# A change to a kernel

A Trainium2 kernel in raw Bass. Each change is traced through the code before it is run; then its result is given, and at the end why.

## The inputs

The reference program's inputs, by name, type and shape:

~~~text
L0_attn_x: float32 [4, 256, 256]
L0_attn_Wq: float32 [256, 256]
L0_attn_Wkv_down: float32 [64, 256]
L0_attn_Wk_up: float32 [256, 64]
L0_attn_Wv_up: float32 [256, 64]
L0_attn_Wo: float32 [256, 256]
L0_ffn_w_fc: float32 [1024, 256]
L0_ffn_w_proj: float32 [256, 1024]
~~~

## The kernel

This version passes the check below. Parts that the changes do not touch are left out, as marked.

~~~python
import concourse.bass as bass
from concourse import mybir
from contextlib import ExitStack
B, T, C, L, H, F = 4, 256, 256, 64, 16, 1024
HD = C // H
P = 128
WINDOW, SINK = 64, 4
TT_ = T // P
CC = C // P
FC = F // P
G = 4
NT = H // G
BLK = 64
LN_EPS, FFN_EPS = 1e-5, 1e-6
BIAS_ROWS = BLK + 2 * H + SINK
MASKED = -(2.0 ** 100)
NORM = 2.0 ** 8
KV_SCALE = 2.0 ** -6
# ... lines 19 to 21 left out
def layer_kernel(nc, x, wq, wkv, wku, wvu, wo, wfc, wproj, c_idf, c_idb, c_mask0, c_mask1,
# ... lines 23 to 29 left out
    with ctx:
        def sb(name, shape, dt):
            return ctx.enter_context(nc.sbuf_tensor(name, shape, dt))
        def sem(name):
            return ctx.enter_context(nc.semaphore(name))
# ... lines 35 to 40 left out
        msink = sb("msink", [P, H * SINK], bf16)
        bias = sb("bias", [BIAS_ROWS, 2 * H + 1, P], bf16)
        mov = sb("mov", [BIAS_ROWS, T], bf16)
        gmask = sb("gmask", [P, G], fp32)
        vsmask = sb("vsmask", [2 * H * SINK, H // 2], fp32)
# ... lines 46 to 56 left out
        wkT = sb("wkT", [P, 2, 2, H // 2, 2, HD], fp16)
# ... lines 58 to 97 left out
        xlT = sb("xlT", [P, 3, TT_, CC, P], fp16)
        lat = sb("lat", [P, T], fp16)
        latS = sb("latS", [P, H, SINK], fp16)
        QH = sb("QH", [P, 2, 2, T], fp16)
        QL = sb("QL", [P, 2, 2, T], fp16)
        KH = sb("KH", [P, 2, NT, T], fp16)
        KL = sb("KL", [P, 2, NT, T], fp16)
        BDH = sb("BDH", [P, 2, H * SINK], fp16)
        BDL = sb("BDL", [P, 2, H * SINK], fp16)
        V = sb("V", [P, 2, 3, H // 2, 3, HD], fp32)
        pair_ones = sb("pair_ones", [P, 3, HD], fp32)
        vs = sb("vs", [2 * H * SINK, H // 2, HD], fp32)
        vsones = sb("vsones", [2 * H * SINK, H // 2, HD], fp32)
        mx = sb("mx", [P, TT_, H], fp32)
        smx = sb("smx", [P, TT_, H], fp32)
        mm = sb("mm", [P, TT_, H], fp32)
        mhl = sb("mhl", [P, TT_, 2, H], bf16)
        E = sb("E", [P, G, NT, T], fp32)
        ES = sb("ES", [2 * H * SINK, T], fp32)
        rden = sb("rden", [P, CC, T], fp32)
        y = sb("y", [P, CC, T], fp32)
        yhT = sb("yhT", [P, CC, T], fp16)
        ylT = sb("ylT", [P, CC, T], fp16)
# ... lines 121 to 138 left out
        aux = ctx.enter_context(nc.psum_tensor("aux", [P, 512], fp32))
        acc = ctx.enter_context(nc.psum_tensor("acc", [P, 512], fp32))
        ps_wq, ps_wkv = ring[2][:, 1, :], aux[:, T:T + CC * L]
# ... lines 142 to 152 left out
        w_abs = [sem(f"w_abs{n}") for n in range(2)]; w_tot = sem("w_tot"); means = sem("means"); w_thr = sem("w_thr"); w_sign = [sem(f"w_sign{n}") for n in range(2)]; w_tern = sem("w_tern")
# ... lines 154 to 157 left out
        lath_ok = stage("lath_ok", 2); latl_ok = stage("latl_ok", 2); qh_ok = stage("qh_ok", 1); q_ok = stage("q_ok", 1)
# ... lines 159 to 165 left out
        pv = stage("pv", CC); rden_ok = stage("rden_ok", CC); y_ok = stage("y_ok", CC)
# ... lines 167 to 172 left out
        def wait(eng, st, b, k=None):
            s, per = st
            v = b * per + (per if k is None else k)
            if v > 0:
                eng.wait_ge(s, v)
        def lat_bank(f):
            return slot("lat", f)[:, 0, 0:T] if f > 1 else aux[:, 0:T]
        x_v = x.rearrange("b (i p) c -> b p i c", p=P)
        out_v = out.rearrange("b (i p) c -> b p i c", p=P)
        def projection_slots(f):
            return [("f_q", f, 0, [(q_ok, f, 1)]), ("f_k", f, 0, [(kl_ok, f, 1)]),
                    ("f_v", f, 0, [(v_ok, f, 1), (vs_ok, f, 1), (red1s, f, 1)])]
        def maxima_slot(f, r):
            return [("f_p1", f, r, [(red1, f, r + 1)])]
        def score_slots(b, rounds):
            return [("p2", b, r, [(ex, b, r + 1)]) for r in rounds]
        def fc_slot(a, i):
            return [("fc", a, i, [(gelu, a, i + 1)])]
        ORDER = [("f_tr", 0, 0, [])] + projection_slots(0)
        for r in range(4):
            ORDER += maxima_slot(0, r)
        for b in range(B):
            f, a = b + 1, b - 1
            second = [("F2", a, 0, [(ffn_ok, a, TT_)])]
# ... lines 197 to 210 stand in the diff
                ORDER += [("F2", b, 0, [])]
        AT = {(name, b, i): n for n, (name, b, i, _) in enumerate(ORDER)}
        def slot(name, b, i=0):
            return ring[(AT[(name, b, i)] + 2) % 3]
        block = ctx.enter_context(nc.Block())
        @block.sync
        def _(sp):
# ... lines 218 to 229 left out
            for dst, src in ((mov, c_mov), (bias, c_bias), (vsones, c_vsones)):
# ... lines 231 to 251 left out
            for b in range(B):
# ... lines 253 to 262 left out
                if b + 2 < B:
                    rows_turned(b + 2)
                if b == B - 1:
# ... lines 266 to 273 left out
            for i in range(TT_):
                sp.wait_ge(last_ok, i + 1)
                sp.dma_start(out_v[B - 1][:, i, :], ob[:, i, :]).then_inc(last_out, 16)
            wait(sp, st_out, B - 2)
            sp.wait_ge(last_out, 16 * TT_)
        @block.gpsimd
        def _(pool):
# ... lines 281 to 284 left out
            for part, v in ((wkT[:], 0.0), (wvT[:, 1], 0.0), (pair_ones[:, 0:3:2], 1.0), (pair_ones[:, 1], 0.0), (spark[:, 0:1], 0.0),
                            (V[:].rearrange("p b j m s d -> p (b j m) s d")[:, :, 1, :], 0.0)):
                nc.gpsimd.memset(part, v).then_inc(memsets, 1)
            pool.wait_ge(memsets, N_SET)
            def norms(k, part):
                pool.wait_ge(bounds, k + 1)
                nc.gpsimd.tensor_tensor(rsq[:, part], sq[:, part], neghalf[:, part], ALU.pow).then_inc(rsqs, 1)
                pool.wait_ge(rsqs, k + 1)
                nc.gpsimd.tensor_tensor(root[:, part], sq[:, part], rsq[:, part], ALU.mult).then_inc(roots, 1)
# ... lines 294 to 342 left out
            for b in range(B):
                if b + 1 < B:
# ... lines 345 to 347 left out
                if b + 2 < B:
# ... lines 349 to 352 left out
                if b == B - 2:
                    first_scale(B - 1)
# ... lines 355 to 357 left out
            hidden_means(B - 1)
            second_scale(B - 1)
        @block.scalar
        def _(act):
# ... lines 362 to 364 left out
            for n, w in enumerate((wq_r, wkv_r, wku_r, wvu_r, wo_r)):
# ... lines 366 to 380 left out
            def up_weights():
# ... lines 382 to 384 left out
                for e in range(2):
                    nc.scalar.activation(wkT[:, 0, e, :, e, :], ps_wku.rearrange("p (m e d) -> p m e d", e=2, d=HD)[:, :, e, :],
# ... lines 387 to 402 left out
            def hidden(b, i):
                wait(act, fc, b, i + 1)
                if i == 0:
                    wait(act, a1_ok, b)
                    wait(act, glo_ok, b - 2)
                    wait(act, varh, b - 2)
                    wait(act, mean_h, b - 2)
                nc.scalar.activation(gl[:, b % 2, i, :], flat(slot("fc", b, i)), ACT.Gelu, scale=a1[:, b % 2, i:i + 1],
                                     accum_out=hsum[:, b % 2, i:i + 1]).then_inc(gelu[0], 1)
# ... lines 412 to 418 left out
            def first_rows_high():
                act.wait_ge(tr_x, 1)
                nc.scalar.activation(xhT[:, 0], slot("f_tr", 0)[:, 0, :].rearrange("p (i c n) -> p i c n", i=TT_, c=CC), ACT.Copy).then_inc(xh_0, 1)
# ... lines 422 to 425 left out
            def hidden_high(b, i):
                wait(act, gelu, b, i + 1)
                if b == 0:
                    act.wait_ge(means, 2)
                wait(act, gT_ok[i], b - 1)
                nc.scalar.activation(gh[:, i, :], gl[:, b % 2, i, :], ACT.Copy, scale=gam_r[:, 0:1]).then_inc(gh_ok[0], 1)
            def sink_exponentials(b):
# ... lines 433 to 435 left out
                wait(act, pv, b - 1)
                nc.scalar.activation(ES[:], aux[:, 0:T], ACT.Exp, scale=un[:, 0:1]).then_inc(exs[0], 1)
            def exponentials(b, r):
                tp, gp = divmod(r, 2)
                wait(act, s2, b, r + 1)
                if r == 0:
                    wait(act, pv, b - 1)
                nc.scalar.activation(E[:, 2 * gp:2 * gp + 2, 2 * tp:2 * tp + 2, :].rearrange("p g t q -> p g (t q)"), slot("p2", b, r)[:],
                                     ACT.Exp, scale=un[:, 0:1]).then_inc(ex[0], 1)
            def latents_high(f):
# ... lines 446 to 448 left out
                nc.scalar.activation(latS[:], lat_bank(f)[:, 0:SINK].unsqueeze(1).to_broadcast([P, H, SINK]),
                                     ACT.Copy).then_inc(lath_ok[0], 1)
            def queries_high(f):
                wait(act, mm_q, f)
                wait(act, q_ok, f - 2)
                nc.scalar.activation(flat(QH[:, f % 2]), slot("f_q", f)[:, 0, :], ACT.Copy).then_inc(qh_ok[0], 1)
            def keys_high(f):
                wait(act, mm_k, f)
                wait(act, s2, f - 2)
                nc.scalar.activation(flat(KH[:, f % 2]), flat(slot("f_k", f)), ACT.Copy, scale=KV_SCALE).then_inc(kh_ok[0], 1)
            def values_moved(f):
                wait(act, mm_v, f)
                wait(act, pv, f - 2)
                nc.scalar.activation(V[:, f % 2].rearrange("p j m s d -> p (j m) s d")[:, :, 0:3:2, :], flat(slot("f_v", f))[:, 0:3 * C]
                                     .rearrange("p (m s d) -> p m s d", s=2, d=HD), ACT.Copy, scale=KV_SCALE).then_inc(v_ok[0], 1)
            def attended_high(b, c):
                wait(act, y_ok, b, c + 1)
                if c == 0:
                    wait(act, mm_wo, b - 1)
                nc.scalar.activation(yhT[:, c, :], y[:, c, :], ACT.Copy).then_inc(yh_ok[0], 1)
            def ffn_scaled(b, i):
                wait(act, pr, b)
                wait(act, a2_ok, b)
                if i == 0:
                    wait(act, xa_ok, b - 1)
                src = acc[:, i * C:(i + 1) * C] if b == 1 else slot("F2", b)[:, i, 0:C]
                nc.scalar.activation(ffn[:, i, :], src, ACT.Copy, scale=a2[:, i:i + 1]).then_inc(ffn_ok[0], 1)
            def attended(b):
                wait(act, mm_wo, b)
                wait(act, o_ok, b - 1)
                nc.scalar.activation(att[:], acc[:].rearrange("p (i c) -> p i c", i=TT_), ACT.Copy, scale=un[:, 1:2]).then_inc(att_ok[0], 1)
# ... lines 480 to 497 left out
            weight_magnitudes(0)
            weight_signs(1, 0, 4)
            weight_magnitudes(1)
            for b in range(B):
                f, a = b + 1, b - 1
                if b + 2 < B:
                    next_rows(b + 2)
# ... lines 505 to 514 stand in the diff
                exponentials(b, 0)
                if b == 0:
                    latents_high(1)
                exponentials(b, 1)
                if b == 0:
                    queries_high(1)
                elif f < B:
                    keys_high(f)
                    hidden_squares(a, 0)
                    hidden_squares(a, 1)
                else:
                    hidden_high(b, 0)
                    hidden_high(b, 1)
                if b == 2:
                    ffn_scaled(a, 0)
                    ffn_scaled(a, 1)
                exponentials(b, 2)
                exponentials(b, 3)
                if b == 1:
                    rows_high(b + 2)
                if b == 1 or f == B:
                    ffn_scaled(a, 0)
                    ffn_scaled(a, 1)
                if f == B:
                    hidden_squares(b, 0)
                    hidden_squares(b, 1)
                if f < B:
                    if b == 0:
                        keys_high(1)
# ... lines 544 to 556 stand in the diff
                    attended_high(b, 0)
                    attended_high(b, 1)
        @block.vector
        def _(dve):
            pro = [0]
            def did_pro(ins):
                pro[0] += 1
                ins.then_inc(dve_pro, 1)
            def settle_pro():
                dve.wait_ge(dve_pro, pro[0])
            def squared_norms(k, part):
                dve.wait_ge(w_sqtot, k + 1)
                nc.vector.tensor_scalar(sq[:, part], acc[:, 0:10].rearrange("p (a c) -> p a c", a=5)[:, part, 0], LEAST, None, ALU.max).then_inc(bounds, 1)
            def scale_factors(k, part):
                dve.wait_ge(rsqs, k + 1)
                nc.vector.tensor_scalar(sc[:, part], rsq[:, part], NORM, None, ALU.mult).then_inc(scales, 1)
            def undo_factors():
                dve.wait_ge(roots, 2)
                did_pro(nc.vector.tensor_scalar(rr[:, 0:1], root[:, 0:1], root[:, 2:3], 1.0 / (NORM ** 2 * HD ** 0.5), ALU.mult, ALU.mult))
                did_pro(nc.vector.tensor_scalar(rr[:, 1:2], root[:, 4:5], root[:, 3:4], NORM ** -2, ALU.mult, ALU.mult))
                settle_pro()
                nc.vector.tensor_scalar(un[:], rr[:], root[:, 1:2], 1.0 / (NORM * KV_SCALE), ALU.mult, ALU.mult).then_inc(undo, 1)
# ... lines 579 to 588 left out
            def key_weights_low():
                dve.wait_ge(scales, 2)
                dve.wait_ge(memsets, N_SET)
                for e in range(2):
                    low(4, 2, wkT[0:L, 1, e, :, e, :], ps_wku[0:L].rearrange("p (m e d) -> p m e d", e=2, d=HD)[:, :, e, :], wkT[0:L, 0, e, :, e, :])
# ... lines 594 to 597 left out
            def weight_means(n):
                at = slice(n, n + 1)
                dve.wait_ge(w_tot, n + 1)
                did_pro(nc.vector.tensor_reduce(out=gsum[:, at], in_=acc[:, n * N_SUM:(n + 1) * N_SUM], axis=AX.X, op=ALU.add))
# ... lines 602 to 607 left out
                nc.vector.tensor_scalar(pthr[:, at], thr[:, at], 0.5, None, ALU.mult).then_inc(w_thr, 1)
# ... lines 609 to 613 left out
            def first_ternary():
                dve.wait_ge(w_abs[0], N_SUM)
                dve.wait_ge(w_thr, 1)
                nc.vector.scalar_tensor_tensor(out=tern[:, 0], in0=flat(wfc_r), scalar=pthr[:, 0:1], in1=signs[:, 0],
                                               op0=ALU.is_gt, op1=ALU.mult).then_inc(w_tern, 1)
            def second_ternary(c):
                dve.wait_ge(w_abs[1], N_SUM)
                dve.wait_ge(w_thr, 2)
# ... lines 622 to 652 left out
            def first_rows_low():
                dve.wait_ge(xh_0, 1)
                nc.vector.tensor_tensor(xlT[:, 0], slot("f_tr", 0)[:, 0, :].rearrange("p (i c n) -> p i c n", i=TT_, c=CC), xhT[:, 0], ALU.subtract).then_inc(xl_0, 1)
# ... lines 656 to 660 left out
            def latents_low(f):
                wait(dve, lath_ok, f)
                nc.vector.tensor_tensor(lat[L:P], lat_bank(f)[L:P], lat[L:P], ALU.subtract).then_inc(latl_ok[0], 1)
                nc.vector.tensor_tensor(latS[L:P], lat_bank(f)[L:P, 0:SINK].unsqueeze(1).to_broadcast([L, H, SINK]), latS[L:P], ALU.subtract).then_inc(latl_ok[0], 1)
            def queries(f):
                wait(dve, qh_ok, f)
                nc.vector.tensor_tensor(flat(QL[:, f % 2]), slot("f_q", f)[:, 0, :], flat(QH[:, f % 2]), ALU.subtract).then_inc(q_ok[0], 1)
            def keys_low(f):
                wait(dve, kh_ok, f)
                nc.vector.scalar_tensor_tensor(out=flat(KL[:, f % 2]), in0=flat(slot("f_k", f)), scalar=KV_SCALE,
                                               in1=flat(KH[:, f % 2]), op0=ALU.mult, op1=ALU.subtract).then_inc(kl_ok[0], 1)
            def sink_keys(f, low_half):
                st, done = (kl_ok, bdl_ok) if low_half else (kh_ok, bdh_ok)
                wait(dve, st, f)
                src = (KL if low_half else KH)[:, f % 2]
                for u in range(2):
                    o = (BDL if low_half else BDH)[:, u, 2 * u * SINK:]
                    o = bass.AP(o.tensor, o.offset, [o.ap[0], [SINK, 2], [NT * SINK, G], [1, SINK]])
                    nc.vector.tensor_tensor(o, src[:, 2 * u:2 * u + 2, 0:SINK].unsqueeze(2).to_broadcast([P, 2, G, SINK]),
                                            gmask[:].unsqueeze(1).unsqueeze(3).to_broadcast([P, 2, G, SINK]), ALU.mult).then_inc(done[0], 1)
            def sink_values(f):
                wait(dve, v_ok, f)
                wait(dve, pv, f - 1, 1)
                nc.vector.scalar_tensor_tensor(out=vs[:], in0=slot("f_v", f)[:, 1, C:C + P].rearrange("p (h d) -> p h d", d=HD), scalar=KV_SCALE,
                                               in1=vsmask[:].unsqueeze(2).to_broadcast([P, H // 2, HD]), op0=ALU.mult, op1=ALU.mult).then_inc(vs_ok[0], 1)
            def sink_row_maxima(f):
                wait(dve, v_ok, f)
                nc.vector.tensor_reduce(out=flat(smx), in_=slot("f_v", f)[:, 1, 512 - TT_ * H * SINK:512].rearrange("p (h s) -> p h s", s=SINK),
                                        axis=AX.X, op=ALU.max).then_inc(red1s[0], 1)
            def maxima(f, r):
                wait(dve, s1, f, r + 1)
                i, gp = divmod(r, 2)
                nc.vector.tensor_reduce(out=mx[:, i, 8 * gp:8 * gp + 8], in_=slot("f_p1", f, r)[:].rearrange("p a (t k) -> p (a t) k", t=NT),
                                        axis=AX.X, op=ALU.max).then_inc(red1[0], 1)
            def row_maxima(f):
# ... lines 696 to 704 left out
            def maxima_moved(b):
                wait(dve, mT, b)
                wait(dve, s2, b - 1)
                nc.vector.tensor_copy(mov[BLK:BLK + 2 * H, :], aux[BLK:BLK + 2 * H, 0:T // 2].bitcast(bf16)).then_inc(mT_ok[0], 1)
            def hidden_low(b, i):
                wait(dve, gh_ok, b, i + 1)
                wait(dve, gT_ok[i], b - 1)
                nc.vector.scalar_tensor_tensor(out=glo[:, i, :], in0=gl[:, b % 2, i, :], scalar=gam_r[:, 0:1],
# ... lines 713 to 719 stand in the diff
                    wait(dve, yl_ok, b - 1)
                    wait(dve, yh_ok, b - 1)
                nc.vector.tensor_tensor(y[:, c, :], o[:, 0:T], rden[:, c, :], ALU.mult).then_inc(y_ok[0], 1)
            def attended_low(b, c):
                wait(dve, yh_ok, b, c + 1)
                if c == 0:
                    wait(dve, mm_wo, b - 1)
                nc.vector.tensor_tensor(ylT[:, c, :], y[:, c, :], yhT[:, c, :], ALU.subtract).then_inc(yl_ok[0], 1)
            def last_sum(b, i):
# ... lines 729 to 732 left out
                nc.vector.scalar_tensor_tensor(out=xff[:, i, :], in0=slot("F2", b)[:, i, 0:C], scalar=a2[:, i:i + 1],
                                               in1=xres[:, i, :], op0=ALU.mult, op1=ALU.add).then_inc(last_xa, 1)
            def last_result(b, i):
# ... lines 736 to 738 left out
                nc.vector.scalar_tensor_tensor(out=ob[:, i, :], in0=(aux, acc)[i][:, 0:C], scalar=un[:, 1:2],
# ... lines 740 to 761 left out
            sink_row_maxima(0)
            maxima(0, 1)
            maxima(0, 2)
            maxima(0, 3)
            row_maxima(0)
            sink_keys(0, True)
            dve.wait_ge(ld_const, N_CONST)
# ... lines 769 to 777 stand in the diff
                    weight_means(0)
                    first_ternary()
                    weight_means(1)
                    row_stats(2)
                    latents_low(1)
                    queries(1)
                    row_norm(2)
                elif b == 1:
# ... lines 786 to 793 left out
                elif b == 2:
# ... lines 795 to 797 left out
                    hidden_low(1, 1)
                if f < B:
                    sink_keys(f, False)
                    keys_low(f)
                    sink_keys(f, True)
                    if b == 0:
                        rows_low(2)
# ... lines 805 to 821 stand in the diff
                    normalised(b, 0)
                    normalised(b, 1)
                    attended_low(b, 0)
                    attended_low(b, 1)
                    for i in range(TT_):
                        last_sum(b, i)
                    for i in range(TT_):
                        last_result(b, i)
        @block.tensor
        def _(pe):
# ... lines 832 to 834 left out
            def take(name, b, i=0):
                n = taken[0]
                taken[0] += 1
                assert ORDER[n][:3] == (name, b, i), (ORDER[n][:3], name, b, i)
                if n >= 3:
                    for st, at, k in ORDER[n - 3][3]:
# ... lines 841 to 850 left out
            def weights_in():
# ... lines 852 to 857 left out
                for c in range(CC):
                    last = nc.tensor.transpose(ps_wkv[:, c * L:(c + 1) * L], wkv_r[:, c * P:(c + 1) * P], idf[0:L, 0:L])
                last.then_inc(w_tr, 1)
                weight_norms(0, UPPER)
                for n, (w, dst) in enumerate(((wku_r, ps_wku), (wvu_r, ps_wvu))):
                    pe.wait_ge(ld_w[2 + n], 32)
                    for h in range(CC):
                        last = nc.tensor.transpose(dst[:, h * P:(h + 1) * P], w[:, h].rearrange("p d l -> p (d l)"), idf[:])
                last.then_inc(w_tr, 1)
            def output_weights_in():
                pe.wait_ge(ld_w[4], 16)
                for c in range(CC):
                    for h in range(CC):
                        last = nc.tensor.transpose(ps_wo[:, c * C + h * P:c * C + (h + 1) * P], wo_r[:, h, c * P:(c + 1) * P], idf[:])
                last.then_inc(w_tr, 1)
            def weight_norms(k, part):
                pe.wait_ge(w_sq, part.stop)
                if k:
                    pe.wait_ge(bounds, k)
                nc.tensor.matmul(acc[:, 2 * part.start:2 * part.stop], ones[:], flat(wsq[:, part]), start=True, stop=True).then_inc(w_sqtot, 1)
            def weight_totals(n):
                pe.wait_ge(w_abs[n], N_SUM)
                pe.wait_ge(bounds, 2)
                if n:
                    pe.wait_ge(w_thr, n)
                nc.tensor.matmul(acc[:, n * N_SUM:(n + 1) * N_SUM], ones[:], wsum[:, n, :], start=True, stop=True).then_inc(w_tot, 1)
            def transposed_rows():
                s = take("f_tr", 0)
                for i in range(TT_):
                    wait(pe, xn_ok, 0, i + 1)
                    for c in range(CC):
                        last = nc.tensor.transpose(s[:, 0, i * C + c * P:i * C + (c + 1) * P], xn[:, i, c * P:(c + 1) * P], idf[:])
                last.then_inc(tr_x, 1)
            def latents(f):
# ... lines 892 to 898 left out
                o = take("lat", f)[:, 0, 0:T] if f > 1 else aux[:, 0:T]
                for n, (x_half, w_half) in enumerate(HALVES):
                    for c in range(CC):
                        last = nc.tensor.matmul(o.rearrange("p (i n) -> p i n", i=TT_), wkvT[:, w_half, c].rearrange("p d l -> p (d l)"), (xhT, xlT)[x_half][:, f % 3, :, c, :],
                                                start=(n == 0 and c == 0), stop=(n == 2 and c == CC - 1))
                last.then_inc(mm_lat[0], 1)
            def q_products(f, tiles=(0, 1)):
                if f == 0:
                    pe.wait_ge(w_ev, 2)
                s = take("f_q", f) if 0 in tiles else slot("f_q", f)
                for u in tiles:
                    for n, (x_half, w_half) in enumerate(((0, 0), (1, 0), (0, 1))):
                        if f == 0 and u == 0 and w_half:
                            pe.wait_ge(w_lo, 3)
                        for c in range(CC):
                            last = nc.tensor.matmul(s[:, 0, u * T:(u + 1) * T].rearrange("p (i n) -> p i n", i=TT_),
                                                    wqT[:, w_half, c, u * P:(u + 1) * P], (xhT, xlT)[x_half][:, f % 3, :, c, :],
                                                    start=(n == 0 and c == 0), stop=(n == 2 and c == CC - 1), skip_group_check=True)
                if 1 in tiles:
                    last.then_inc(mm_q[0], 1)
            def k_products(f):
                wait(pe, lath_ok, f)
                wait(pe, latl_ok, f)
# ... lines 922 to 925 left out
                for t in range(NT):
                    if f == 0 and t == 2:
                        pe.wait_ge(w_lo, N_V)
                    for w_half in range(2):
                        last = nc.tensor.matmul(s[:, t // 2, (t % 2) * T:(t % 2 + 1) * T],
                                                wkT[:, w_half, t % 2, t // 2 * G:t // 2 * G + G].rearrange("p g e d -> p (g e d)"), lat[:],
                                                start=(w_half == 0), stop=(w_half == 1), skip_group_check=True)
                last.then_inc(mm_k[0], 1)
            def v_products(f):
                s = take("f_v", f)
                for j in range(3):
                    for w_half in range(2):
                        last = nc.tensor.matmul(s[:, j // 2, (j % 2) * C:(j % 2 + 1) * C], lat[:, BLK * j:BLK * j + P],
                                                wvT[:, w_half], start=(w_half == 0), stop=(w_half == 1), skip_group_check=True)
                for w_half in range(2):
                    for d in range(2):
                        nc.tensor.matmul(s[BLK * d:BLK * d + BLK, 1, C:C + P], latS[:].rearrange("p h s -> p (h s)"), wvT[:, w_half, d * P:(d + 1) * P],
                                         start=(w_half == 0), stop=(w_half == 1), skip_group_check=True)
                sink_maxima(f, s[:, 1, 512 - TT_ * H * SINK:512]).then_inc(mm_v[0], 1)
            def sink_maxima(f, o):
# ... lines 946 to 949 left out
                nc.tensor.matmul(o[:, 0:H * SINK], idb[:], msink[:], start=True, stop=False, skip_group_check=True)
                for i in range(TT_):
                    for u in range(2):
                        last = nc.tensor.matmul(o[:, i * H * SINK:(i + 1) * H * SINK], QH[:, f % 2, u, i * P:(i + 1) * P], BDH[:, u, :],
                                                start=False, stop=(u == 1), skip_group_check=True)
                return last
            def window_maxima(f, r):
# ... lines 957 to 961 left out
                for a in range(2):
                    nc.tensor.matmul(s[:, a, :].rearrange("p (t k) -> p t k", t=NT), idb[:],
                                     (mask0, mask1)[i][:].unsqueeze(1).to_broadcast([P, NT, P]), start=True, stop=False, skip_group_check=True)
                for t in range(NT):
                    for q0, n, k0 in (((0, P, 0),), ((P, BLK, BLK), (P + BLK, BLK, P)))[i]:
                        for a in range(2):
                            g = 32 * (2 * gp + a)
                            last = nc.tensor.matmul(s[q0 % P:q0 % P + n, a, P * t:P * t + P], QH[g:g + 32, f % 2, t // 2, q0:q0 + n], KH[g:g + 32, f % 2, t, k0:k0 + P],
                                                    start=False, stop=True, skip_group_check=True)
                last.then_inc(s1[0], 1)
            def window_maxima_paired(f, i):
                pair = []
                for r in (2 * i, 2 * i + 1):
                    s = take("f_p1", f, r)
                    pair.append(s)
                    for a in range(2):
                        nc.tensor.matmul(s[:, a, :].rearrange("p (t k) -> p t k", t=NT), idb[:],
                                         (mask0, mask1)[i][:].unsqueeze(1).to_broadcast([P, NT, P]), start=True, stop=False, skip_group_check=True)
                for t in range(NT):
                    for q0, n, k0 in (((0, P, 0),), ((P, BLK, BLK), (P + BLK, BLK, P)))[i]:
                        for g in range(G):
                            last = nc.tensor.matmul(pair[g // 2][q0 % P:q0 % P + n, g % 2, P * t:P * t + P], QH[32 * g:32 * g + 32, f % 2, t // 2, q0:q0 + n],
                                                    KH[32 * g:32 * g + 32, f % 2, t, k0:k0 + P], start=False, stop=True, skip_group_check=True)
                last.then_inc(s1[0], 2)
            def fc_tile(b, i):
                pe.wait_ge(fcT_ok, 16)
                s = take("fc", b, i)
                for n in range(2):
                    for m, (c, src) in enumerate([(c, src) for src in (xhT, xlT) for c in range(CC)]):
                        last = nc.tensor.matmul(s[:, n, :].rearrange("p (k n) -> p k n", n=P), src[:, b % 3, i, c, :], fcT[:, 4 * n:4 * n + 4, c, :],
                                                start=(m == 0), stop=(m == 2 * CC - 1))
# ... lines 993 to 999 stand in the diff
                    last = nc.tensor.transpose(aux[BLK:BLK + 2 * H, 0:T // 2].bitcast(bf16)[:, i * P:(i + 1) * P],
                                               mhl[:, i].rearrange("p a h -> p (a h)"), idb[:])
                last.then_inc(mT[0], 1)
            def sink_scores(b):
                wait(pe, mT_ok, b)
                wait(pe, q_ok, b)
                wait(pe, bdl_ok, b)
                if b == 0:
                    pe.wait_ge(ld_const, N_CONST)
                n = H * SINK
                for d in range(2):
                    nc.tensor.matmul(aux[d * n:(d + 1) * n, 0:T], bias[:, 2 * H, 0:n], mov[:], start=True, stop=False, skip_group_check=True)
                for u in range(2):
                    for K, q in ((BDH, QH), (BDH, QL), (BDL, QH)):
                        for d in range(2):
                            last = nc.tensor.matmul(aux[d * n:(d + 1) * n, 0:T], K[:, u, :], q[:, b % 2, u, :], start=False,
                                                    stop=(u == 1 and K is BDL), skip_group_check=True)
                last.then_inc(s2s[0], 1)
            def window_scores_paired(b, tp):
                pair = []
                for gp in range(2):
                    s = take("p2", b, 2 * tp + gp)
                    pair.append(s)
                    for j in range(2):
                        for a in range(2):
                            hm = NT * (2 * gp + a) + 2 * tp + j
                            nc.tensor.matmul(s[:, a, T * j:T * j + BLK], bias[:, hm, :], mov[:, 0:BLK],
                                             start=(j == 0), stop=False, skip_group_check=True)
                            nc.tensor.matmul(s[:, a, T * j + BLK:T * j + T], bias[:, H + hm, :], mov[:, BLK:T],
                                             start=False, stop=False, skip_group_check=True)
                for j in range(2):
                    t = 2 * tp + j
                    for q0, n, k0 in ((0, P, 0), (P, BLK, BLK), (P + BLK, BLK, P)):
                        for K, q in ((KH, QH), (KH, QL), (KL, QH)):
                            for g in range(G):
                                last = nc.tensor.matmul(pair[g // 2][:, g % 2, T * j + q0:T * j + q0 + n], K[32 * g:32 * g + 32, b % 2, t, k0:k0 + P],
                                                        q[32 * g:32 * g + 32, b % 2, t // 2, q0:q0 + n], start=False, stop=True, skip_group_check=True)
                last.then_inc(s2[0], 2)
            def second_product(b, i, o):
                wait(pe, gT_ok[i], b)
                pe.wait_ge(prT_ok, 16)
                if b == 1 and i == 0:
                    wait(pe, att_ok, b)
                for k in range(FC):
                    for src in (ghT, gloT):
                        last = nc.tensor.matmul(o.rearrange("p (c n) -> p c n", n=P), src[:, i, k, :], prT[:, :, k, :],
                                                start=((i == 0 or b != 1) and k == 0 and src is ghT),
                                                stop=(k == FC - 1 and src is gloT), skip_group_check=True)
                last.then_inc(pr[0], 1)
# ... lines 1049 to 1074 stand in the diff
                wait(pe, yh_ok, b)
                wait(pe, yl_ok, b)
                for j in range(TT_):
                    for n, (y_half, w_half) in enumerate(HALVES):
                        for c in range(CC):
                            last = nc.tensor.matmul(acc[:, j * C:(j + 1) * C], (yhT, ylT)[y_half][:, c, j * P:(j + 1) * P], woT[:, w_half, c, :],
                                                    start=(n == 0 and c == 0), stop=(n == 2 and c == CC - 1), skip_group_check=True)
                last.then_inc(mm_wo[0], 1)
            def last_output_product(b):
                for c in range(CC):
                    wait(pe, yh_ok, b, c + 1)
                    wait(pe, yl_ok, b, c + 1)
                    if c == 0:
                        wait(pe, y_ok, b)
                    for j, o in enumerate((aux, acc)):
                        for n, (y_half, w_half) in enumerate(HALVES):
                            last = nc.tensor.matmul(o[:, 0:C], (yhT, ylT)[y_half][:, c, j * P:(j + 1) * P], woT[:, w_half, c, :],
                                                    start=(n == 0 and c == 0), stop=(n == 2 and c == CC - 1), skip_group_check=True)
                        if c == CC - 1:
                            last.then_inc(mm_last, 1)
# ... lines 1095 to 1101 left out
            q_products(0)
            k_products(0)
            v_products(0)
            for r in range(4):
                window_maxima(0, r)
                kept_busy(2, aux)
            weight_totals(0)
            kept_busy(4, aux)
            for b in range(B):
# ... lines 1111 to 1121 stand in the diff
                    latents(1)
                    q_products(1)
                    window_scores_paired(0, 1)
                    k_products(1)
                else:
                    window_scores_paired(b, 0)
                    if f < B:
                        k_products(f)
                    if b == 2:
                        second_product(1, 0, acc[:, 0:C])
                        second_product(1, 1, acc[:, C:2 * C])
                    if f == B:
                        bank = take("F2", a)
                        for i in range(TT_):
# ... lines 1136 to 1156 stand in the diff
                    last_bank = take("F2", b)
                    for i in range(TT_):
                        second_product(b, i, last_bank[:, i, 0:C])
                    last_output_product(b)
def shape_constants():
    import numpy as np
    def bf16_bits(a):
        return (np.ascontiguousarray(a, np.float32).view(np.uint32) >> 16).astype(np.uint16)
# ... lines 1165 to 1167 left out
    q, j = np.arange(T)[:, None], np.arange(T)[None, :]
# ... lines 1169 to 1173 left out
    sink = np.where(np.arange(SINK)[None, :] <= q - WINDOW, 0.0, MASKED)
    k["c_msink"] = bf16_bits(np.tile(sink[0:P], (1, H)))
    bias = np.zeros((BIAS_ROWS, 2 * H + 1, P), np.float32)
    for hm in range(H):
# ... lines 1178 to 1181 left out
        bias[BLK + hm, 2 * H, hm * SINK:(hm + 1) * SINK] = 1.0
        bias[BLK + H + hm, 2 * H, hm * SINK:(hm + 1) * SINK] = 1.0
        for s in range(SINK):
            bias[BLK + 2 * H + s, 2 * H, hm * SINK + s] = MASKED
    k["c_bias"] = bf16_bits(bias)
    mov = np.zeros((BIAS_ROWS, T), np.float32)
    mov[0:BLK] = np.tile(np.eye(BLK), (1, T // BLK))
    mov[BLK + 2 * H:] = (sink != 0).T
# ... lines 1190 to 1192 left out
    hm = np.arange(H * SINK) // SINK
    own = (8 * (hm % NT // 2) + 2 * (hm // NT) + hm % 2)[:, None] == np.arange(H)[None, :]
    k["c_vsmask"] = np.concatenate([own[:, 0:H // 2], own[:, H // 2:]]).astype(np.float32)
    k["c_vsones"] = np.repeat(k["c_vsmask"][:, :, None], HD, 2)
# ... lines 1197 to 1199 left out
def kernel(**inputs):
# ... lines 1201 to 1209 left out
    args.append(nc.dram_tensor("out_0", (B, T, C), mybir.dt.float32, kind="ExternalOutput").ap())
# ... lines 1211 to 1213 left out
~~~

## The check

Each version is built for the chip and then run in the instruction-level simulator with its race detector on. The run must end, and the outputs must be finite and agree with the reference within bounds. A version can fail by a data race, a semaphore race, a deadlock, NaN or inf, wrong values, a read of memory that it has not written, or a refusal by the build. The simulator fills memory that was never written with NaN and refuses most reads of bytes that still belong to an earlier tile.

## Change 1, to the kernel above

~~~diff
--- before.py
+++ after.py
@@ -197,14 +197,14 @@
             if 0 < b and f < B:
                 q_slot, k_slot, v_slot = projection_slots(f)
                 ORDER += [("lat", f, 0, [(latl_ok, f, 2)]), q_slot] + score_slots(b, (0, 1)) + [k_slot] + score_slots(b, (2, 3))
-                ORDER += (second if b == 1 else []) + [v_slot]
+                ORDER += [v_slot]
             elif b == 0:
                 q_slot, *other_slots = projection_slots(f)
                 ORDER += score_slots(b, (0, 1)) + [q_slot] + score_slots(b, (2, 3)) + other_slots
             else:
                 ORDER += score_slots(b, (0, 1)) + second + score_slots(b, (2, 3))
             if f < B:
-                ORDER += maxima_slot(f, 0) + maxima_slot(f, 1)
+                ORDER += maxima_slot(f, 0) + maxima_slot(f, 1) + (second if b == 1 else [])
                 ORDER += fc_slot(b, 0) + maxima_slot(f, 2) + maxima_slot(f, 3) + fc_slot(b, 1)
                 ORDER += fc_slot(f, 0) + fc_slot(f, 1) if f == B - 1 else []
             else:
@@ -505,10 +505,14 @@
                 if 0 < b and f < B:
                     latents_high(f)
                     queries_high(f)
+                    attended_high(a, 1)
+                if f == B:
+                    attended(a)
                 if b:
-                    attended(a)
                     table_ahead(a, ACT.Exp)
                 sink_exponentials(b)
+                if 0 < b and f < B:
+                    attended(a)
                 if f == B:
                     hidden_squares(a, 0)
                     hidden_squares(a, 1)
@@ -544,13 +548,13 @@
                         rows_high(2)
                     values_moved(f)
                     table_ahead(b, ACT.Gelu)
+                    hidden(b, 0)
+                    hidden_high(b, 0)
                     attended_high(b, 0)
-                    hidden(b, 0)
-                    attended_high(b, 1)
-                    hidden_high(b, 0)
                     hidden(b, 1)
                     hidden_high(b, 1)
                     if f == B - 1:
+                        attended_high(b, 1)
                         hidden(f, 0)
                         hidden(f, 1)
                 else:
@@ -713,7 +717,7 @@
                                                in1=gh[:, i, :], op0=ALU.mult, op1=ALU.subtract).then_inc(glo_ok[0], 1)
             def normalised(b, c):
                 wait(dve, pv, b, c + 1)
-                o = (acc, aux)[c]
+                o = (aux, acc)[c]
                 nc.vector.reciprocal(rden[:, c, :], o[:, T:2 * T]).then_inc(rden_ok[0], 1)
                 wait(dve, rden_ok, b, c + 1)
                 if c == 0:
@@ -769,9 +773,15 @@
             for b in range(B):
                 f, a = b + 1, b - 1
                 if f == B:
+                    attended_low(a, 0)
+                    attended_low(a, 1)
                     hidden_low(a, 0)
+                maxima_moved(b)
+                if f == B:
                     hidden_low(a, 1)
-                maxima_moved(b)
+                elif b:
+                    attended_low(a, 0)
+                    attended_low(a, 1)
                 if b == 0:
                     rows_low(1)
                     undo_factors()
@@ -805,17 +815,15 @@
                     if b == 1:
                         row_norm(3)
                         rows_low(3)
-                    normalised(b, 0)
                     sink_values(f)
                     sink_row_maxima(f)
                     maxima(f, 0)
                     maxima(f, 1)
-                    normalised(b, 1)
-                    attended_low(b, 0)
-                    attended_low(b, 1)
+                    normalised(b, 0)
                     maxima(f, 2)
                     maxima(f, 3)
                     row_maxima(f)
+                    normalised(b, 1)
                 else:
                     hidden_low(b, 0)
                     hidden_low(b, 1)
@@ -993,7 +1001,7 @@
                 last.then_inc(fc[0], 1)
             def maxima_transposed(b):
                 wait(pe, m_ok, b)
-                wait(pe, y_ok, b - 1)
+                wait(pe, y_ok, b - 1, 1)
                 if b == 0:
                     wait(pe, latl_ok, 0)
                 for i in range(TT_):
@@ -1049,26 +1057,29 @@
             def values(b, c):
                 n = H * SINK
                 wait(pe, ex, b, 2 * c + 2)
+                o = (aux, acc)[c]
                 if c == 0:
                     wait(pe, vs_ok, b)
                     wait(pe, v_ok, b)
                     wait(pe, exs, b)
+                    if b == 0:
+                        wait(pe, latl_ok, 1)
+                else:
                     wait(pe, att_ok, b - 1)
                     if b == 2:
                         wait(pe, ffn_ok, 1)
-                    if b + 1 < B:
-                        wait(pe, latl_ok, b + 1)
-                    for part, w in enumerate((vs, vsones)):
-                        for d, o in enumerate((acc, aux)):
-                            nc.tensor.matmul(o[:, part * T:(part + 1) * T], w[d * n:(d + 1) * n].rearrange("p h d -> p (h d)"), ES[d * n:(d + 1) * n],
-                                             start=(part == 0), stop=False, skip_group_check=True)
+                    if b == 0:
+                        pe.wait_ge(w_thr, 2)
+                for part, w in enumerate((vs, vsones)):
+                    nc.tensor.matmul(o[:, part * T:(part + 1) * T], w[c * n:(c + 1) * n].rearrange("p h d -> p (h d)"), ES[c * n:(c + 1) * n],
+                                     start=(part == 0), stop=False, skip_group_check=True)
                 for s in range(2):
                     for q0, m, j in ((0, P, 0), (P, BLK, 1), (P + BLK, BLK, 2)):
                         for part in range(2):
                             for k in range(4):
                                 t, g = 2 * c + s, k
                                 w = pair_ones[:, s:s + 2, :] if part else V[:, b % 2, j, 4 * c + k, s:s + 2, :]
-                                last = nc.tensor.matmul((acc, aux)[c][32 * k:32 * k + 32, part * T + q0:part * T + q0 + m], w.rearrange("p a d -> p (a d)"),
+                                last = nc.tensor.matmul(o[32 * k:32 * k + 32, part * T + q0:part * T + q0 + m], w.rearrange("p a d -> p (a d)"),
                                                         E[:, g, t, q0:q0 + m], start=False, stop=True, skip_group_check=True)
                 last.then_inc(pv[0], 1)
             def output_product(b):
@@ -1111,11 +1122,13 @@
                 f, a = b + 1, b - 1
                 if 0 < b and f < B:
                     latents(f)
-                    q_products(f, (0,))
+                    q_products(f)
+                if f == B:
+                    output_product(a)
                 maxima_transposed(b)
+                sink_scores(b)
                 if 0 < b and f < B:
-                    q_products(f, (1,))
-                sink_scores(b)
+                    output_product(a)
                 if b == 0:
                     window_scores_paired(0, 0)
                     weight_totals(1)
@@ -1136,21 +1149,20 @@
                             second_product(a, i, bank[:, i, 0:C])
                     window_scores_paired(b, 1)
                 if f < B:
+                    v_products(f)
+                    window_maxima_paired(f, 0)
                     values(b, 0)
                     if b == 1:
                         bank = take("F2", 0)
                         for i in range(TT_):
                             second_product(0, i, bank[:, i, 0:C])
-                    v_products(f)
-                    window_maxima_paired(f, 0)
-                    values(b, 1)
                     fc_tile(b, 0)
                     window_maxima_paired(f, 1)
                     fc_tile(b, 1)
+                    values(b, 1)
                     if f == B - 1:
                         fc_tile(f, 0)
                         fc_tile(f, 1)
-                    output_product(b)
                 else:
                     values(b, 0)
                     values(b, 1)
~~~

### Trace

1. Hunks in order.
- H1: ring `ORDER`; `("F2",0)` moves behind `f_v`, `f_p1` 0 and 1 at b=1.
- H2, H3 (ScalarE): `attended_high(a,1)` moves to the head of the next trip; `attended(a)` moves behind `sink_exponentials(b)` for b=1,2; for b=2 `attended_high(2,1)` stays in its trip. Touches `yh_ok`, `att_ok`, `acc`.
- H4: `normalised` reads `(aux, acc)[c]`.
- H5, H6 (VectorE): `attended_low(a,·)` moves to the next trip; `normalised(b,0)` and `(b,1)` move later.
- H7: `maxima_transposed` waits `y_ok` 2(b-1)+1, no longer 2b.
- H8: `values`: c=0 writes `aux`, c=1 writes `acc`; the seed matmuls split per c; waits regrouped; the `latl_ok(b+1)` wait kept for b=0 only.
- H9, H10 (TensorE): `output_product(a)` moves to the next trip; `values` and F2 move later.

2. Ring order. With slot index (n+2)%3 and `take` waiting on entry n-3, trip b=1 takes lat2, q2, p2 0,1, k2, p2 2,3, v2, p1 0,1, F2, fc0, p1 2,3, fc1. The TensorE loop takes them in that order, so the assert holds. Can a release wait on later TensorE work? F2 waits `red1s(2)`, `vs_ok(2)`, `v_ok(2)`; `sink_values(2)` needs `pv` 3, given by `values(1,0)`, issued just before the F2 take. Closed there.

3. Who consumes F2(0)? `ORDER` releases it on `ffn_ok(0)` = 2, taken by p1 round 3 at b=1. ScalarE at b=1 runs `ffn_scaled(0,0)`, `ffn_scaled(0,1)` after `exponentials(1,3)` and before `values_moved(2)`. `ffn_scaled` has `wait(act, pr, b)`, so it needs both `second_product(0,i)`.

4. Where is `second_product(0,·)` now on TensorE? After `v_products(2)`, `window_maxima_paired(2,0)`, `values(1,0)`, and `take("F2",0)`. That take waits on entry n-3 = `f_v(2)`, whose list holds `(v_ok, 2, 1)`, value 3. `v_ok` reaches 3 only in `values_moved(2)` on ScalarE. Is `values_moved(2)` ahead of `ffn_scaled(0,·)` in the ScalarE program? The printed loop reads:
```
if b == 1 or f == B:
    ffn_scaled(a, 0)
    ffn_scaled(a, 1)
...
if f < B:
    ... values_moved(f)
```
At b=1, a=0, f=2: `ffn_scaled(0,0)` comes first and waits `pr` ≥ 0·per+per. `values_moved(2)` comes after it.

5. Can `pr` be met by another increment? `pr` is incremented only by `last.then_inc(pr[0], 1)` in `second_product`. The TensorE calls in order: `second_product(0,i)` at b=1, `second_product(1,i)` at b=2, `(2,i)` and `(3,i)` at b=3. The first of all is `second_product(0,0)`, behind `take("F2",0)`. The definition of stage `pr` is left out; `wait` with k=None gives v = per, and any per ≥ 1 gives v > 0, so the wait is emitted. `pr` is 0 until F2(0) is taken.

6. Does `take` really wait on those entries? Printed: `if n >= 3: for st, at, k in ORDER[n - 3][3]:`; the body is left out. The list entries are (stage, batch, count), the arguments of `wait`. Which entry is n-3 for F2? New order: …, p2(1,3), `f_v`(2) at n-3, `f_p1`(2,0) at n-2, `f_p1`(2,1) at n-1, F2 at n. So F2(0) shares the ring slot of `f_v(2)` and inherits its three releases. In the old order F2 stood at n with k2 at n-3 (`kl_ok(2)`), which `keys_high(2)` on ScalarE feeds before `ffn_scaled`; that is why the old order had no cycle.

7. The cycle, set out with numbers:
- TensorE: `take("F2",0)` waits `v_ok` ≥ 3 (`v_ok` per 1 follows from one increment per `values_moved`; f=2 gives 2·1+1).
- ScalarE: `v_ok` goes to 3 in `values_moved(2)`, behind `ffn_scaled(0,0)` in one program.
- ScalarE: `ffn_scaled(0,0)` waits on `pr`, raised only after the take.
The Trainium skill, "PSUM — Partial Sum Buffer", states that the ScalarE queue is strict FIFO, so `values_moved(2)` cannot pass the waiting instruction.

8. Does TensorE stop even earlier in the same cycle? `values(1,0)` waits `vs_ok(1)`, `v_ok(1)`, `exs(1)`, all from earlier work, so it runs. On VectorE `sink_values(2)` begins with `wait(dve, v_ok, f)`, value 3, and blocks as well; `sink_row_maxima(2)` likewise. All three releases of the F2 slot hang on `values_moved(2)`. Step 2's closure of `vs_ok(2)` looked only at `pv` and is corrected here: its `v_ok` wait is never met.

9. Is a race met before that point? Trip b=0 and the head of b=1.
- `values(0,0)` writes all of `aux`. Earlier readers: `latents_low(1)` (wait `latl_ok(1)` kept, which follows `lath_ok(1)`), `sink_exponentials(0)` (`exs`), `maxima_moved(0)` (`mT_ok` in `sink_scores`). Each has its wait.
- `values(0,1)` writes `acc`; last reader is `weight_means(1)`, covered by `pe.wait_ge(w_thr, 2)`.
- `maxima_transposed(1)` writes `aux` after `y_ok` ≥ 1, the multiply of `normalised(0,0)`, the only reader of what `values(0,0)` wrote in `aux` apart from its reciprocal, ordered by `rden_ok`.
- `output_product(0)` writes `acc` after `yh_ok` 2 and `yl_ok` 2; `attended_high(0,1)` waits `y_ok` 2, so `normalised(0,1)` has read `acc`.
- `values(1,0)` without `latl_ok(2)`: `lat_bank(2)` is a ring slot, not `aux`; no conflict.

10. Row-tile bank rule for the split seeds. For c=0 the seeds use partitions 0..63 into `aux`, for c=1 partitions 64..127 into `acc`; both seeds of one bank share a row tile. The following matmuls use `E` on all 128 partitions. In the new order `values(0,1)`'s 64..127 seeds sit directly before those full-row matmuls in `acc`; the skill's rule names different row tiles of one tiling mode, and these are a 64-row tile and a 128-row matmul. Whether the detector flags this is not settled by the printed lines; it remains a small risk. `start=(part == 0)` clears the bank over four quadrants (M = 8·16 = 128), part 1 overwrites, the rest add.

11. An earlier hang? Head of b=1 on ScalarE: `latents_high(2)`, `queries_high(2)`, `attended_high(0,1)` (`y_ok` 2, from `values(0,1)` already issued). `table_ahead(0, Exp)` now precedes `attended(0)`; its body is left out. VectorE: `maxima_moved(1)`, then `attended_low(0,·)`, whose `yh_ok` 2 is reachable. TensorE `output_product(0)` follows `sink_scores(1)`. No cycle shows in printed lines before step 7.

12. Later places, briefly. `second_product(1,0)` waits `att_ok(1)`, raised after `output_product(1)`, issued earlier in trip 2. `values(2,1)` keeps `att_ok(1)` and `ffn_ok(1)`. `yh_ok` increments stay in order 0,1 per batch. These are not reached if step 7 holds.

13. Weighing. The cycle of steps 4 to 8 holds on every schedule: F2(0) needs `v_ok` 3, ScalarE holds `values_moved(2)` behind a wait on `pr`. It rests on the `take` loop waiting on the listed releases. The row-tile point of step 10 is only possible. The forecast is a deadlock in trip b=1.

Verdict before the run: it deadlocks (chance of passing: 5 in 100).

### Result

The version deadlocked.

~~~text
DeadlockException: Deadlock detected!
simulate(): machine quiescent with 5 timeline(s) still parked — deadlock:
  Core 0: PE waits for ACT, ACT waits for PE.
  Core 0: PE is stuck at I-1911 (EventSemaphore, just before kernel.py:1053): v_ok (Sem154) is 2 and must be >= 3. ACT I-428 (Activation, kernel.py:462) would add 1, but comes 5 instructions after I-421, where ACT is stuck; 1 more instruction would add to it.
  Core 0: ACT is stuck at I-421 (EventSemaphore, just before kernel.py:475): pr (Sem190) is 0 and must be >= 2. PE I-1928 (Matmult, kernel.py:1053) would add 1, but comes 17 instructions after I-1911, where PE is stuck; 7 more instructions would add to it.
  Core 0: PL is stuck at I-233 (EventSemaphore, just before kernel.py:331): ffn_ok (Sem191) is 0 and must be >= 2. ACT I-422 (Activation, kernel.py:475) would add 1, but comes 1 instruction after I-421, where ACT is stuck; 5 more instructions would add to it.
  Core 0: SP is stuck at I-98 (DMACopy, kernel.py:270): xa_ok (Sem200) is 0 and must be >= 1. PL I-234 (TensorTensor, kernel.py:331) would add 1, but comes 1 instruction after I-233, where PL is stuck; 2 more instructions would add to it.
  Core 0: DVE is stuck at I-796 (EventSemaphore, just before kernel.py:688): v_ok (Sem154) is 2 and must be >= 3. ACT I-428 (Activation, kernel.py:462) would add 1, but comes 5 instructions after I-421, where ACT is stuck; 1 more instruction would add to it.
~~~

## Trying a fix

Steps 4 to 8 found the deadlock: `v_ok` 2 of 3 at `take("F2", 0)`, `pr` 0 of 2 before `values_moved(2)`. Separately, `sink_values(f)` overwrites `vs` after the first `pv` of batch b, before the deferred c=1 seeds read it; as long as `vs` is one buffer and `sink_values` waits for that `pv` only, those seeds must precede it.

~~~diff
--- before.py
+++ after.py
@@ -537,5 +537,5 @@
                 if b == 1:
                     rows_high(b + 2)
-                if b == 1 or f == B:
+                if f == B:
                     ffn_scaled(a, 0)
                     ffn_scaled(a, 1)
@@ -548,4 +548,7 @@
                         rows_high(2)
                     values_moved(f)
+                    if b == 1:
+                        ffn_scaled(a, 0)
+                        ffn_scaled(a, 1)
                     table_ahead(b, ACT.Gelu)
                     hidden(b, 0)
@@ -1065,13 +1068,12 @@
                     if b == 0:
                         wait(pe, latl_ok, 1)
-                else:
+                        pe.wait_ge(w_thr, 2)
                     wait(pe, att_ok, b - 1)
                     if b == 2:
                         wait(pe, ffn_ok, 1)
-                    if b == 0:
-                        pe.wait_ge(w_thr, 2)
-                for part, w in enumerate((vs, vsones)):
-                    nc.tensor.matmul(o[:, part * T:(part + 1) * T], w[c * n:(c + 1) * n].rearrange("p h d -> p (h d)"), ES[c * n:(c + 1) * n],
-                                     start=(part == 0), stop=False, skip_group_check=True)
+                    for part, w in enumerate((vs, vsones)):
+                        for d, bank in enumerate((aux, acc)):
+                            nc.tensor.matmul(bank[:, part * T:(part + 1) * T], w[d * n:(d + 1) * n].rearrange("p h d -> p (h d)"), ES[d * n:(d + 1) * n],
+                                             start=(part == 0), stop=False, skip_group_check=True)
                 for s in range(2):
                     for q0, m, j in ((0, P, 0), (P, BLK, 1), (P + BLK, BLK, 2)):
~~~

`values_moved(2)` no longer stands behind `pr`, so the F2 slot frees, and `ffn_scaled(0, i)` still precedes `hidden(1, 0)`. Both seeds now precede the first `pv`; `att_ok(b - 1)` precedes the awaited exponentials on ScalarE, so the earlier wait closes no cycle. `acc` has no printed use between the two `values` calls. Left-out Pool waits and release counts remain the main risk; no new storage is needed. Chance of passing: 85 in 100.

The patched version passed the check.

The pass confirms that the cycle is gone. The hunk in `values` was not tested alone, so the `vs` overwrite rests on the code, and the patched version was not run on a chip. Moving `ffn_scaled(0, i)` cures the deadlock. The seeds for `acc` go back ahead of the first `pv`, so the waits on `att_ok` and `ffn_ok` again stand in `values(b, 0)`, joined at b=0 by the wait on `w_thr`, which the version before change 1 did not have there. This gives up that part of the split.

## Why change 1 failed

The rule comes from the code and the message: an engine passes no unmet wait, so a slot's release must not stand behind a wait on that slot's next user. Before the change F2(0) inherited `f_k`(2) with `kl_ok`, fed by `keys_high(2)` ahead of `ffn_scaled`.

The second fault is read from the code and reported by no run. A count frees a buffer only if every read of it stands ahead of the increment that reaches the count. Before the change all four seed matmuls stood in `values(b, 0)`, so the wait `wait(dve, pv, f - 1, 1)` covered every read of `vs`. The change left that wait as it was and moved half of the reads into `values(b, 1)`, behind a `take` that waits on `vs_ok(b + 1)`. Those reads are therefore ordered after the overwrite: wrong values rather than a race.

A chip would hang too (not run): the waits are explicit in the code, and the Trainium skill, "Debugging Trainium Hangs", lists unsatisfiable semaphore waits as a cause.

The trace in hindsight. Step 4 decided it; step 7 gave the pair and `v_ok` ≥ 3 as in the message. Step 2 is false in "Can a release wait on later TensorE work? ... Closed there": `v_ok` 3 depends on `second_product(0, i)` through ScalarE; step 8 corrected it. Steps 5, 6 and 7 rested on left-out lines: the `pr` stage (the message gives 2), the `take` body (I-1911 shows the wait), the `v_ok` count (3). Step 11's doubt on `table_ahead` is settled: no earlier hang. Steps 9 and 12 missed the overwrite of `vs`: already at b=0 the take in `fc_tile(0, 0)` waits on `vs_ok(1)`, so `sink_values(1)` has rewritten `vs` before `values(0, 1)` reads it. Step 10's row-tile risk was not reported in the failing run; the patched version issues the seeds of both banks in `values(b, 0)`, so its pass does not test the split placement and settles nothing about the chip.

To carry over. When an entry moves in a three-slot ring order, recompute, for it and for every entry it passes or that follows closely enough, which entry now stands three places before. Then check that none of that earlier entry's releases depends, directly or through another engine's waits, on the results of the entry that takes its slot.
